# A change to a kernel

A Trainium2 kernel in raw Bass. Each change is traced through the code before it is run; then its result is given, and at the end why.

## The inputs

The reference program's inputs, by name, type and shape:

~~~text
x: float32 [16, 128, 256]
ctx_1024: float32 [16, 128, 256]
L0_xattn_Wq: float32 [256, 256]
L0_xattn_bq: float32 [256]
L0_xattn_Wk: float32 [256, 256]
L0_xattn_bk: float32 [256]
L0_xattn_Wv: float32 [256, 256]
L0_xattn_bv: float32 [256]
L0_xattn_Wo: float32 [256, 256]
L0_xattn_bo: float32 [256]
L0_ffn_wr: float32 [256, 8]
L0_ffn_br: float32 [8]
L0_ffn_w1: float32 [8, 256, 1024]
L0_ffn_b1: float32 [8, 1024]
L0_ffn_w2: float32 [8, 1024, 256]
L0_ffn_b2: float32 [8, 256]
~~~

## The kernel

This version passes the check below. Parts that the changes do not touch are left out, as marked.

~~~python
from contextlib import ExitStack
import concourse.bass as bass
from concourse import mybir
ALU = mybir.AluOpType
ACT = mybir.ActivationFunctionType
AX_X = mybir.AxisListType.X
F32 = mybir.dt.float32
F16 = mybir.dt.float16
BF16 = mybir.dt.bfloat16
I32 = mybir.dt.int32
def cross_attention_moe_kernel(nc, x, ctxT, wqT, bqT, wkT, bkT, wvT, bv, woT, bo, wr, br, w1, b1T, w2, b2, out):
    NB, S, D = x.shape
    P = 128
    KC = D // P
    HEADS = 16
    HD = D // HEADS
    HG = P // HD
    E, _, F = w1.shape
    FC = F // P
    NTOK = NB * S
    TILES = NTOK // P
    SLOTS = (NTOK + E * (P - 1)) // P
    SLOTS_W = SLOTS + SLOTS % 2
    EPS = 1e-5
    SCALE = float(HD) ** -0.5
    OUT_OF_BOUNDS = 2 * NTOK
    Y_RING = 3
    STRIP = 32
    STRIPS = P // STRIP
    PAIR = STRIP // HD
    RECORDS = 3
    AHEAD = 6
    FIRST = 10
# ... lines 34 to 40 stand in the diff
        def sb(name, shape, dt=F32):
            return ctx.enter_context(nc.sbuf_tensor(name, shape, dt))
# ... lines 43 to 47 left out
        gathered = sb("gathered", [P, SLOTS, 2 * D])
        xeT = sb("xeT", [P, 2, KC, P])
# ... lines 50 to 58 left out
        warm = sb("warm", [P, 1])
# ... lines 60 to 65 left out
        before = sb("before", [P, P], F16)
# ... lines 67 to 73 left out
        minus_half = sb("minus_half", [P, 1])
        tok_i = sb("tok_i", [P, NB], I32)
        tok1 = sb("tok1", [P, NB])
# ... lines 77 to 86 left out
        ones_pair = sb("ones_pair", [P, PAIR, STRIP])
# ... lines 88 to 94 left out
        probsT = sb("probsT", [P, STRIPS, KC * PAIR, P])
# ... lines 96 to 104 left out
        logits = sb("logits", [P, NB, E])
        best = sb("best", [P, NB])
# ... lines 107 to 112 stand in the diff
        place_hot = inputs[:, 2 * NB * D:2 * NB * D + NB * P // 2].bitcast(F16).rearrange("p (b k) -> p b k", k=P)
        hit = sb("hit", [P, NB, LATE])
        chosen = sb("chosen", [P, NB, LATE], F16)
        one_col = sb("one_col", [P, 1])
        PAD = E
        n_i = sb("n_i", [P, E], I32)
        n_sh = sb("n_sh", [P, E], I32)
        tiles = sb("tiles", [P, E])
        used = sb("used", [P, E + 1])
        used_16 = sb("used_16", [P, E])
        gap = sb("gap", [P, E])
        ends = sb("ends", [P, 4, PAD + E])
        slot_i = sb("slot_i", [P, SLOTS_W], I32)
        slot_f = sb("slot_f", [P, SLOTS_W])
        passed, passed_gap = (sb(n, [P, LATE, E]) for n in ("passed", "passed_gap"))
        slot_e = sb("slot_e", [P, SLOTS_W])
        slot_sum = sb("slot_sum", [P, SLOTS_W])
        slot_e_i = sb("slot_e_i", [P, SLOTS_W], I32)
        late_f = sb("late_f", [P, LATE])
        late_used = sb("late_used", [P, LATE])
        slot_code = sb("slot_code", [P, SLOTS_W])
        ids = sb("ids", [P, SLOTS_W])
        ids_pad = sb("ids_pad", [P, SLOTS_W])
        gather_i = sb("gather_i", [P, SLOTS_W], I32)
        scatter_i = sb("scatter_i", [P, SLOTS_W], I32)
        banks = [psum(f"bank{i}", [P, 512]) for i in range(8)]
        S_BANK, U_BANK, K_BANK, M_BANK, V_BANK = banks[0:4], banks[4], banks[5], banks[6], banks[7]
        H_BANK, Y_BANK = (banks[0:2], banks[4:6]), banks[2:4]
        records = nc.dram_tensor("records", [NTOK, 2 * D], F32).ap()
        names = """consts_pool masks_done wq_in wk_in wv_in wo_in wr_in bias_in w2_in b2_in bv_in bk_in bq_in
            bv_rep_done bv_ready bo_done ln1_stats ln1_aggr ln1_root xn_done xb_done xT_ready xT_taken q_ready q_taken qa_done
# ... lines 144 to 150 stand in the diff
        GROUPS = ((0, 1), (1, 2), (2, 4), (4, 8), (8, 12), (12, 16))
        group_of = [next(i for i, (lo, hi) in enumerate(GROUPS) if lo <= b < hi) for b in range(NB)]
        x_in = [sem(f"x_in{i}") for i in range(len(GROUPS))]
        ctx_in = [sem(f"ctx_in{i}") for i in range(len(GROUPS))]
        record_out = [sem(f"record_out{i}") for i in range(RECORDS)]
# ... lines 156 to 162 stand in the diff
            if n > 0:
                eng.wait_ge(sm[name], min(n, NB))
        block = ctx.enter_context(nc.Block())
        @block.sync
        def _(sp):
            def load_x(i):
                lo, hi = GROUPS[i]
                sp.dma_start(x_all[:, lo:hi], x[lo:hi].rearrange("b p d -> p b d")).then_inc(x_in[i], 16)
            def load_ctx(i):
                lo, hi = GROUPS[i]
                sp.dma_start(ctx_all[:, lo:hi].rearrange("p b c s -> p (b c) s"),
                             ctxT[lo:hi].rearrange("b (c p) s -> p (b c) s", p=P)).then_inc(ctx_in[i], 16)
# ... lines 175 to 192 left out
            for i in range(3, len(GROUPS)):
                load_x(i)
# ... lines 195 to 201 stand in the diff
            with nc.sync.register("slot_expert_sp") as reg:
                def load_up_weights(s):
                    sp.reg_load(reg, slot_e_i[0:1, s:s + 1])
# ... lines 205 to 207 left out
                    sp.dma_start(w1_slot[:, s % 2], w1[bass.ds(e, 1)].rearrange("o (c p) f -> p (o c) f", p=P))\
                        .then_inc(w1_in[s % 2], 16)
# ... lines 210 to 216 stand in the diff
                for s in range(EARLY, SLOTS):
                    load_up_weights(s)
        @block.gpsimd
        def _(pool):
            g = nc.gpsimd
            g.memset(ident[:], 0.0)
            g.memset(minus_half[:], -0.5)
            g.iota(iota_part_i[:], pattern=[[1, 1]], base=0, channel_multiplier=1).then_inc(sm["consts_pool"], 1)
            pool.wait_ge(sm["consts_pool"], 1)
            g.affine_select(out=ident[:], in_=ident[:], compare_op=ALU.not_equal, fill=1.0, base=0,
                            pattern=[[-1, P]], channel_multiplier=1).then_inc(sm["consts_pool"], 1)
            def attention_constants():
# ... lines 229 to 236 left out
                g.memset(ends[:], 0.0).then_inc(sm["consts_pool"], 1)
            def routing_constants():
# ... lines 239 to 246 left out
                g.iota(slot_i[:], pattern=[[1, SLOTS_W]], base=0, channel_multiplier=0).then_inc(sm["consts_pool"], 1)
# ... lines 248 to 252 left out
                g.tensor_copy(slot_f[:], slot_i[:]).then_inc(sm["consts_pool"], 1)
            def inverse_root(b, mean_var, spread, minus, root, step, aggr, steps, last):
                pool.wait_ge(sm[aggr], b + 1)
                if b >= 2:
                    pool.wait_ge(sm[last], b - 1)
                i = b % 2
                g.tensor_scalar(minus[:, i:i + 1], mean_var[:, i, 0:1], -1.0, 0.0, ALU.mult, ALU.add)
                g.tensor_scalar(spread[:, i:i + 1], mean_var[:, i, 1:2], EPS, 1.0, ALU.add, ALU.mult).then_inc(sm[steps], 1)
                pool.wait_ge(sm[steps], 6 * b + 1)
                g.tensor_tensor(root[:, i:i + 1], spread[:, i:i + 1], minus_half[:], ALU.pow).then_inc(sm[steps], 1)
                pool.wait_ge(sm[steps], 6 * b + 2)
                g.tensor_tensor(step[:, 0:1], root[:, i:i + 1], root[:, i:i + 1], ALU.mult).then_inc(sm[steps], 1)
                pool.wait_ge(sm[steps], 6 * b + 3)
                g.tensor_tensor(step[:, 1:2], step[:, 0:1], spread[:, i:i + 1], ALU.mult).then_inc(sm[steps], 1)
                pool.wait_ge(sm[steps], 6 * b + 4)
                g.tensor_scalar(step[:, 2:3], step[:, 1:2], -0.5, 1.5, ALU.mult, ALU.add).then_inc(sm[steps], 1)
                pool.wait_ge(sm[steps], 6 * b + 5)
                g.tensor_tensor(root[:, i:i + 1], root[:, i:i + 1], step[:, 2:3], ALU.mult).then_inc(sm[steps], 1)
                pool.wait_ge(sm[steps], 6 * b + 6)
            def normalize_x(b):
                inverse_root(b, mean_var1, spread1, minus1, root1, step1, "ln1_aggr", "ln1_root", "xn_done")
                wait_for(pool, "xT_ready", b - 1)
                g.tensor_scalar(xn[:, b % 2], x_all[:, b], minus1[:, b % 2:b % 2 + 1], root1[:, b % 2:b % 2 + 1],
                                ALU.add, ALU.mult).then_inc(sm["xn_done"], 1)
            def normalize_x1(b):
                inverse_root(b, mean_var2, spread2, minus2, root2, step2, "ln2_aggr", "ln2_root", "xn2_done")
                r = record[:, b % RECORDS]
                g.tensor_scalar(r[:, D:2 * D], r[:, 0:D], minus2[:, b % 2:b % 2 + 1], root2[:, b % 2:b % 2 + 1],
                                ALU.add, ALU.mult).then_inc(sm["xn2_done"], 1)
            def own_queries(b):
                pool.wait_ge(sm["q_taken"], b + 1)
# ... lines 284 to 289 left out
            def add_bo(b):
# ... lines 291 to 293 left out
                g.tensor_tensor(x_all[:, b], x_all[:, b], bo_all[:], ALU.add).then_inc(sm["xb_done"], 1)
# ... lines 295 to 297 left out
            normalize_x(1)
            pool.wait_ge(sm["masks_done"], 5)
# ... lines 300 to 305 stand in the diff
                for b in range(mid, hi):
# ... lines 307 to 313 stand in the diff
                    .then_inc(y_out[s % Y_RING], 16)
            def gather(s):
                rows = records[0:FIRST * P, :] if s < EARLY else records[:, :]
                g.indirect_dma_start(out=gathered[:, s], out_offset=None, in_=rows,
                                     in_offset=bass.IndirectOffsetOnAxis(ap=gather_i[:, s:s + 1], axis=0))\
                    .then_inc(gathered_in[s], 16)
            def wait_records(n):
                for i in range(RECORDS):
                    pool.wait_ge(record_out[i], 16 * ((n - 1 - i) // RECORDS + 1))
# ... lines 323 to 345 stand in the diff
            for s in range(SLOTS):
                scatter(s)
                if s + EARLY + AHEAD < SLOTS:
                    gather(s + EARLY + AHEAD)
            for i in range(Y_RING):
                pool.wait_ge(y_out[i], 16 * ((SLOTS - 1 - i) // Y_RING + 1))
        @block.scalar
        def _(act):
            a = nc.scalar
            def rep(v, n):
                return v.rearrange("(o n) -> o n", o=1).broadcast_to([P, n])
# ... lines 357 to 359 left out
            act.dma_start(br_sb[:], rep(br, E)).then_inc(sm["bias_in"], 16)
            act.dma_start(b1_sb[:], b1T).then_inc(sm["bias_in"], 16)
# ... lines 362 to 368 stand in the diff
                wait_for(act, "st_ready", b - 1)
                for c in range(KC):
                    for i in range(PAIR):
                        ins = a.activation(k_pair[:, b % 2, c, i], K_BANK[:, P * c:P * (c + 1)], ACT.Identity,
                                           scale=own[:, i:i + 1], bias=bk_pair[:, i, c:c + 1])
                ins.then_inc(sm["k_taken"], 1)
            def take_v(b):
                act.wait_ge(sm["v_ready"], b + 1)
                wait_for(act, "av_ready", b - 1)
# ... lines 378 to 380 left out
                ins.then_inc(sm["v_taken"], 1)
            def take_xT(b):
                act.wait_ge(sm["xT_ready"], b + 1)
                wait_for(act, "q_ready", b)
                a.copy(xnT[:], M_BANK[:, D:2 * D].rearrange("p (c s) -> p c s", c=KC)).then_inc(sm["xT_taken"], 1)
            def exps(b):
                act.wait_ge(sm["st_ready"], b + 1)
                wait_for(act, "av_ready", b)
                for j in range(STRIPS):
                    ins = a.activation(probsT[:, j].rearrange("p h k -> p (h k)"), S_BANK[j][:], ACT.Exp, scale=SCALE)
                ins.then_inc(sm["exp_done"], 1)
            def take_x2T(b):
                act.wait_ge(sm["x2T_ready"], b + 1)
                wait_for(act, "xT_ready", b + 6)
                wait_for(act, "logits_ready", b)
                a.copy(x2T[:], M_BANK[:, 0:D].rearrange("p (c s) -> p c s", c=KC)).then_inc(sm["x2T_taken"], 1)
            def take_q(b):
# ... lines 398 to 402 left out
                ins.then_inc(sm["q_taken"], 1)
# ... lines 404 to 415 left out
            def gelu(s, half, reg):
# ... lines 417 to 419 left out
                act.wait_ge(sm["hT_ready"], s * 2 + half + 1)
                for c in range(half * 4, half * 4 + 4):
# ... lines 422 to 431 stand in the diff
                exps(b)
                if b == 0:
                    take_v(1)
                    take_xT(2)
                elif live(b + 2):
                    take_q(b + 2)
                if live(b - 2):
# ... lines 439 to 459 stand in the diff
                gelu(2, 1, reg)
                act.wait_ge(sm["slots_done"], 2)
                for s in range(EARLY, SLOTS):
                    a.reg_load(reg, slot_e_i[0:1, s:s + 1])
# ... lines 464 to 466 left out
        def _(dve):
            v = nc.vector
            def masks():
                dve.wait_ge(sm["consts_pool"], 1)
                v.tensor_scalar(strip_i[:], iota_part_i[:], STRIP - 1, None, ALU.bitwise_and).then_inc(sm["masks_done"], 1)
# ... lines 472 to 481 left out
                v.tensor_tensor(own_top[:], own[:], top[:], ALU.add).then_inc(sm["masks_done"], 1)
# ... lines 483 to 486 left out
            def spread_bv():
                dve.wait_ge(sm["bv_in"], 16)
                v.tensor_copy(bv_rep[:], bv_col[:].unsqueeze(2).broadcast_to([P, KC, P])).then_inc(sm["bv_rep_done"], 1)
# ... lines 490 to 496 left out
            def stats_x1(b):
                dve.wait_ge(sm["x1_done"], b + 1)
# ... lines 499 to 510 left out
            def shift_queries(b):
                dve.wait_ge(sm["nm_ready"], b + 1)
                dve.wait_ge(sm["qa_done"], b + 1)
                for i in range(PAIR):
                    mine = q_pair[:, b % 2, i].rearrange("p c s -> p (c s)")
                    ins = v.scalar_tensor_tensor(out=mine, in0=M_BANK[:, 0:D], scalar=top[:, i:i + 1], in1=mine,
                                                 op0=ALU.mult, op1=ALU.add)
                ins.then_inc(sm["q2_done"], 1)
            def weigh(b):
                dve.wait_ge(sm["av_ready"], b + 1)
                v.reciprocal(recips[:], U_BANK[:, D:2 * D]).then_inc(sm["recip_done"], 1)
# ... lines 522 to 525 left out
            def residual(b):
# ... lines 527 to 530 left out
                v.tensor_tensor(record[:, b % RECORDS, 0:D], U_BANK[:, 0:D], x_all[:, b], ALU.add).then_inc(sm["x1_done"], 1)
# ... lines 532 to 538 left out
            def link(ins):
                n[0] += 1
                ins.then_inc(sm["table"], 1)
                dve.wait_ge(sm["table"], n[0])
            def choose(stage):
                lo, hi, _ = STAGES[stage]
# ... lines 545 to 547 left out
                dve.wait_ge(sm["logits_taken"], hi)
                link(v.tensor_tensor(logits[:, lo:hi], logits[:, lo:hi], br_sb[:].unsqueeze(1).broadcast_to(by_expert), ALU.add))
                link(v.tensor_reduce(best[:, lo:hi], logits[:, lo:hi], AX_X, ALU.max))
                link(v.tensor_tensor(keyed[:, lo:hi], logits[:, lo:hi], best[:, lo:hi].unsqueeze(2).broadcast_to(by_expert),
                                     ALU.is_equal))
                link(v.tensor_tensor(keyed[:, lo:hi], keyed[:, lo:hi], rev[:].unsqueeze(1).broadcast_to(by_expert), ALU.mult))
                link(v.tensor_reduce(key[:, lo:hi], keyed[:, lo:hi], AX_X, ALU.max))
                v.tensor_tensor(onehot[:, lo:hi], keyed[:, lo:hi], key[:, lo:hi].unsqueeze(2).broadcast_to(by_expert),
                                ALU.is_equal).then_inc(sm["onehot_done"], 1)
                dve.wait_ge(sm["onehot_done"], stage + 1)
                link(v.tensor_scalar(e_code[:, lo:hi], key[:, lo:hi], -float(TILES), float(E * TILES), ALU.mult, ALU.add))
# ... lines 559 to 566 stand in the diff
                link(v.tensor_reduce(rank[:, lo:hi], ranked[:, lo:hi], AX_X, ALU.add))
                link(v.tensor_copy(rank_i[:, lo:hi], rank[:, lo:hi]))
# ... lines 569 to 575 stand in the diff
                by_place = [P, mid - lo, P]
                v.tensor_tensor(place_hot[:, lo:mid], iota_row[:].unsqueeze(1).broadcast_to(by_place),
                                place[:, lo:mid].unsqueeze(2).broadcast_to(by_place), ALU.is_equal)\
                    .then_inc(sm["place_hot_dve"], 1)
# ... lines 580 to 595 stand in the diff
                                     ends[:, 3, PAD:].unsqueeze(1).broadcast_to(by_slot), ALU.is_ge))
                v.tensor_reduce(slot_e[:, first:last], past, AX_X, ALU.add)
                link(v.tensor_tensor(past_gap, past, gap[:].unsqueeze(1).broadcast_to(by_slot), ALU.mult))
                link(v.tensor_reduce(slot_sum[:, first:last], past_gap, AX_X, ALU.add))
                v.tensor_scalar(slot_e_i[:, first:last], slot_e[:, first:last], float(E - 1), None, ALU.min)\
# ... lines 601 to 606 stand in the diff
                link(v.tensor_scalar(used_16[:], used[:, 1:E + 1], float(TILES), None, ALU.add))
                link(v.tensor_scalar(late_f[:], slot_f[:, EARLY:SLOTS], -float(EARLY), None, ALU.add))
                link(v.tensor_scalar(late_used[:], late_f[:], used[:, 0:1], None, ALU.add))
            def choose_tokens(stage):
# ... lines 611 to 666 stand in the diff
                    v.tensor_copy(xeT[:, s % 2], V_BANK[:, 0:D].rearrange("p (c s) -> p c s", c=KC))\
                        .then_inc(sm["xeT_taken"], 1)
                def add_b2(s):
                    v.reg_load(reg, slot_e_i[0:1, s:s + 1])
                    e = nc.s_assert_within(v.snap(reg), 0, E - 1)
                    dve.wait_ge(gathered_in[s], 16)
                    v.tensor_tensor(gathered[:, s, 0:D], gathered[:, s, 0:D], b2_sb[:, bass.ds(e * D, D)], ALU.add)\
                        .then_inc(sm["b2_done"], 1)
                def finish(s):
# ... lines 676 to 678 left out
                        dve.wait_ge(y_out[s % Y_RING], s // Y_RING * 16)
                    v.tensor_tensor(y_sb[:, s % Y_RING], gathered[:, s, 0:D], Y_BANK[s % 2][:, 0:D], ALU.add)\
# ... lines 681 to 699 stand in the diff
                take_xe(3)
                add_b2(3)
                finish(2)
                take_xe(4)
                for s in range(EARLY, SLOTS):
                    if s + 2 < SLOTS:
                        take_xe(s + 2)
                    if s + 1 < SLOTS:
# ... lines 708 to 710 left out
        def _(pe):
            t = nc.tensor
            def scores(b):
                pe.wait_ge(sm["q_taken"], b + 1)
                pe.wait_ge(sm["k_taken"], b + 1)
                wait_for(pe, "exp_done", b)
                for c in range(KC):
                    for j in range(STRIPS):
                        rows = slice(STRIP * j, STRIP * (j + 1))
# ... lines 720 to 725 stand in the diff
                wait_for(pe, "x1_done", b)
# ... lines 727 to 729 left out
                for c in range(KC):
                    for i in range(PAIR):
                        for j in range(STRIPS):
# ... lines 733 to 750 stand in the diff
            def project_k(b):
                if b == 0:
# ... lines 753 to 759 stand in the diff
                                       start=(c == 0), stop=(c == KC - 1))
                ins.then_inc(sm["k_ready"], 1)
            def turn_peaks(b):
# ... lines 763 to 765 left out
                for c in range(KC):
                    ins = t.transpose(M_BANK[:, P * c:P * (c + 1)], peaks[:, c], ident[:])
                ins.then_inc(sm["nm_ready"], 1)
            def project_v(b):
                if b == 0:
                    pe.wait_ge(sm["wv_in"], 16)
                wait_for(pe, "q_taken", b + 1)
# ... lines 773 to 793 left out
            def turn_x1(b):
                pe.wait_ge(sm["xn2_done"], b + 1)
                wait_for(pe, "q2_done", b + 3)
                wait_for(pe, "xT_taken", b + 5)
                wait_for(pe, "x2T_taken", b)
                for c in range(KC):
                    ins = t.transpose(M_BANK[:, P * c:P * (c + 1)], record[:, b % RECORDS, D + P * c:D + P * (c + 1)], ident[:])
                ins.then_inc(sm["x2T_ready"], 1)
            def project_q(b):
# ... lines 803 to 805 left out
                wait_for(pe, "v_taken", b)
                wait_for(pe, "q_taken", b)
# ... lines 808 to 812 left out
            def project_o(b):
                pe.wait_ge(sm["o_done"], b + 1)
                for c in range(KC):
                    ins = t.matmul(U_BANK[:, 0:D], oT[:, c], wo_sb[:, c], start=(c == 0), stop=(c == KC - 1))
                ins.then_inc(sm["y_ready"], 1)
# ... lines 818 to 829 left out
            def count_ranks(stage, bank):
                lo, hi, _ = STAGES[stage]
                m = hi - lo
                pe.wait_ge(sm["onehot_done"], stage + 1)
                t.matmul(bank[:, 0:(m + 1) * E], before[:], onehot[:, lo:hi + 1].rearrange("p b e -> p (b e)"), start=True, stop=False)
                for b in range(hi):
                    later = max(b + 1 - lo, 0)
                    ins = t.matmul(bank[:, later * E:(m + 1) * E], ones[:],
                                   onehot[:, b:b + 1].broadcast_to([P, m + 1 - later, E]), start=False, stop=(b == hi - 1))
                ins.then_inc(sm["rank_ready"], 1)
# ... lines 840 to 846 stand in the diff
                for b in range(hi):
                    ins = t.matmul(bank[:, 0:last - first], place_hot[:, b], chosen[:, b, 0:last - first],
                                   start=(b == 0), stop=(b == hi - 1))
# ... lines 850 to 855 stand in the diff
                if b == 1:
                    project_q(2)
                if live(b - 1):
# ... lines 859 to 886 stand in the diff
                    turn_x(2)
                    project_bv()
                elif live(b + 3):
# ... lines 890 to 903 stand in the diff
                for c in range(KC):
                    ins = t.transpose(V_BANK[:, P * c:P * (c + 1)], gathered[:, s, D + P * c:D + P * (c + 1)], ident[:])
                ins.then_inc(sm["xeT_ready"], 1)
            def up(s, halves=(0, 1)):
                if halves[0] == 0:
                    pe.wait_ge(w1_in[s % 2], (s // 2 + 1) * 16)
# ... lines 910 to 917 stand in the diff
                for f in range(halves[0] * 4, halves[-1] * 4 + 4):
                    for c in range(KC):
                        ins = t.matmul(H_BANK[s % 2][f // 4][:, P * (f % 4):P * (f % 4 + 1)],
                                       w1_slot[:, s % 2, c, P * f:P * (f + 1)], xeT[:, s % 2, c],
                                       start=(c == 0), stop=(c == KC - 1))
                    if f % 4 == 3:
                        ins.then_inc(sm["hT_ready"], 1)
            def down(s, reg, halves=(0, 1)):
                if halves[0] == 0:
                    t.reg_load(reg, slot_e_i[0:1, s:s + 1])
# ... lines 928 to 939 left out
            with nc.tensor.register("slot_expert_0") as reg0, nc.tensor.register("slot_expert_1") as reg1:
                pe.wait_ge(sm["w2_in"], 16 * E)
# ... lines 942 to 958 stand in the diff
                down(2, reg0)
                turn_xe(3)
                up(3)
                turn_xe(4)
                for s in range(EARLY, SLOTS):
                    if s + 1 < SLOTS:
                        up(s + 1)
                    if s + 2 < SLOTS:
                        turn_xe(s + 2)
                    down(s, (reg0, reg1)[s % 2])
def kernel(x, ctx_1024, L0_xattn_Wq, L0_xattn_bq, L0_xattn_Wk, L0_xattn_bk, L0_xattn_Wv, L0_xattn_bv, L0_xattn_Wo,
# ... lines 970 to 974 left out
    E, F = np.asarray(L0_ffn_b1).shape
# ... lines 976 to 993 left out
~~~

## The check

Each version is built for the chip and then run in the instruction-level simulator with its race detector on. The run must end, and the outputs must be finite and agree with the reference within bounds. A version can fail by a data race, a semaphore race, a deadlock, NaN or inf, wrong values, a read of memory that it has not written, or a refusal by the build. The simulator fills memory that was never written with NaN and refuses most reads of bytes that still belong to an earlier tile.

## Change 1, to the kernel above

~~~diff
--- before.py
+++ after.py
@@ -34,7 +34,6 @@
     EARLY = 3
     LATE = SLOTS - EARLY
     WARM = 20
-    LAST = NB + 4
     assert FIRST * P - E * (P - 1) > (EARLY - 1) * P
     assert S == P and D == KC * P and E * TILES == P
     with ExitStack() as ctx:
@@ -107,6 +106,8 @@
         keyed = sb("keyed", [P, NB, E])
         key = sb("key", [P, NB])
         onehot = sb("onehot", [P, NB + 1, E], F16)
+        early_ranks = sb("early_ranks", [P, (FIRST + 1) * E])
+        fold_4, fold_2 = sb("fold_4", [P, EARLY, E // 2]), sb("fold_2", [P, EARLY, E // 4])
         ranked = sb("ranked", [P, NB, E])
         rank, place, e_code, code = (sb(n, [P, NB]) for n in ("rank", "place", "e_code", "code"))
         rank_i, tile_i, place_i = (sb(n, [P, NB], I32) for n in ("rank_i", "tile_i", "place_i"))
@@ -144,7 +145,7 @@
             k_ready k_taken v_ready v_taken s_ready max_done nm_ready q2_done st_ready exp_done av_ready recip_done o_done
             y_ready x1_done ln2_stats ln2_aggr ln2_root xn2_done x2T_ready x2T_taken logits_ready logits_taken
             onehot_done rank_ready rank_taken places_done place_hot_dve place_hot_pool chosen_done table
-            ids_ready ids_taken index_done slots_done
+            table_pool rank_saved tiles_done codes_done ids_ready ids_taken gather_ready scatter_ready slots_done
             xeT_ready xeT_taken hT_ready gelu_done ye_ready ye_done
             b2_done""".split()
         sm = {n: sem(n) for n in names}
@@ -156,7 +157,8 @@
         w1_in = [sem("w1_in0"), sem("w1_in1")]
         gathered_in = [sem(f"gathered_in{i}") for i in range(SLOTS)]
         y_out = [sem(f"y_out{i}") for i in range(Y_RING)]
-        STAGES = ((0, FIRST, 6), (FIRST, NB, 13))
+        STAGES = ((0, FIRST, FIRST), (FIRST, NB, 13))
+        RANKS, IDS = (K_BANK[:, D + P:], M_BANK), (V_BANK, M_BANK)
         def live(b):
             return 0 <= b < NB
         def wait_for(eng, name, n):
@@ -195,7 +197,7 @@
                 load_ctx(i)
             sp.dma_start(b2_sb[:], b2.rearrange("(o n) -> o n", o=1).broadcast_to([P, E * D])).then_inc(sm["b2_in"], 16)
             load_down_weights(0)
-            for b in range(FIRST + 3):
+            for b in range(FIRST + 2):
                 save_record(b)
                 if b + 1 < E:
                     load_down_weights(b + 1)
@@ -210,7 +212,7 @@
                 sp.wait_ge(sm["slots_done"], 1)
                 load_up_weights(0)
                 load_up_weights(1)
-                for b in range(FIRST + 3, NB):
+                for b in range(FIRST + 2, NB):
                     save_record(b)
                 load_up_weights(2)
                 sp.wait_ge(sm["slots_done"], 2)
@@ -300,6 +302,42 @@
             own_queries(0)
             normalize_x(2)
             routing_constants()
+            n_pool = [0]
+            def link(ins):
+                n_pool[0] += 1
+                ins.then_inc(sm["table_pool"], 1)
+                pool.wait_ge(sm["table_pool"], n_pool[0])
+            def fold(out, in_):
+                link(g.tensor_tensor(fold_4[:], in_[:, :, 0:4], in_[:, :, 4:8], ALU.add))
+                link(g.tensor_tensor(fold_2[:], fold_4[:, :, 0:2], fold_4[:, :, 2:4], ALU.add))
+                link(g.tensor_tensor(out, fold_2[:, :, 0], fold_2[:, :, 1], ALU.add))
+            def name_early_slots():
+                by_slot = [P, EARLY, E]
+                index = slot_f[:, 0:EARLY]
+                past, past_gap = passed[:, 0:EARLY], passed_gap[:, 0:EARLY]
+                pool.wait_ge(sm["tiles_done"], 1)
+                g.tensor_scalar(gap[:], tiles[:], -1.0, float(TILES), ALU.mult, ALU.add)
+                link(g.tensor_tensor(ends[:, 0, PAD:], tiles[:], used[:, 0:E], ALU.subtract))
+                for k, shift in enumerate((1, 2, 4)):
+                    link(g.tensor_tensor(ends[:, k + 1, PAD:], ends[:, k, PAD:], ends[:, k, PAD - shift:PAD + E - shift], ALU.add))
+                for s in range(EARLY):
+                    ins = g.tensor_scalar(past[:, s], ends[:, 3, PAD:], float(s), 1.0, ALU.is_le, ALU.mult)
+                link(ins)
+                fold(slot_e[:, 0:EARLY], past)
+                g.tensor_scalar(slot_e_i[:, 0:EARLY], slot_e[:, 0:EARLY], float(E - 1), 0.0, ALU.min, ALU.add)\
+                    .then_inc(sm["slots_done"], 1)
+                link(g.tensor_tensor(past_gap, past, gap[:].unsqueeze(1).broadcast_to(by_slot), ALU.mult))
+                fold(slot_sum[:, 0:EARLY], past_gap)
+                link(g.tensor_tensor(slot_code[:, 0:EARLY], slot_sum[:, 0:EARLY], index, ALU.add))
+            def choose_early_tokens():
+                by_slot = [P, FIRST, EARLY]
+                pool.wait_ge(sm["codes_done"], 1)
+                for s in range(EARLY):
+                    ins = g.tensor_scalar(hit[:, 0:FIRST, s], code[:, 0:FIRST], slot_code[:, s:s + 1], one_col[:],
+                                          ALU.is_equal, ALU.mult)
+                link(ins)
+                g.tensor_tensor(chosen[:, 0:FIRST, 0:EARLY], hit[:, 0:FIRST, 0:EARLY],
+                                tok1[:, 0:FIRST].unsqueeze(2).broadcast_to(by_slot), ALU.mult).then_inc(sm["chosen_done"], 1)
             def place_rows(stage):
                 lo, hi, mid = STAGES[stage]
                 pool.wait_ge(sm["places_done"], stage + 1)
@@ -307,7 +345,7 @@
                     g.tensor_scalar(place_hot[:, b], iota_row[:], place[:, b:b + 1], one_col[:], ALU.is_equal, ALU.mult)\
                         .then_inc(sm["place_hot_pool"], 1)
             def scatter(s):
-                pool.wait_ge(sm["index_done"], 2 if s < EARLY else 4)
+                pool.wait_ge(sm["scatter_ready"], 1 if s < EARLY else 2)
                 pool.wait_ge(sm["ye_done"], s + 1)
                 g.indirect_dma_start(out=out[:, :], out_offset=bass.IndirectOffsetOnAxis(ap=scatter_i[:, s:s + 1], axis=0),
                                      in_=y_sb[:, s % Y_RING], in_offset=None, bounds_check=NTOK - 1, oob_is_err=False)\
@@ -323,23 +361,25 @@
             for b in range(NB):
                 if live(b + 3):
                     normalize_x(b + 3)
+                if b == FIRST + 4:
+                    name_early_slots()
+                    choose_early_tokens()
+                if b == FIRST + 5:
+                    pool.wait_ge(sm["ids_taken"], 1)
+                    link(g.tensor_scalar(gather_i[:, 0:EARLY], ids[:, 0:EARLY], -1.0, 0.0, ALU.add, ALU.max))
+                    wait_records(FIRST)
+                    pool.wait_ge(sm["x1_done"], 2 * EARLY)
+                    for s in range(EARLY):
+                        gather(s)
                 if live(b - 2):
                     normalize_x1(b - 2)
                 if live(b + 1):
                     own_queries(b + 1)
                 add_bo(b)
-                if b == NB - 2:
-                    place_rows(0)
-            pool.wait_ge(sm["index_done"], 1)
-            wait_records(FIRST)
-            pool.wait_ge(sm["x1_done"], 2 * EARLY)
-            gather(0)
-            gather(1)
             normalize_x1(NB - 2)
-            gather(2)
             normalize_x1(NB - 1)
             place_rows(1)
-            pool.wait_ge(sm["index_done"], 3)
+            pool.wait_ge(sm["gather_ready"], 1)
             wait_records(NB)
             for s in range(EARLY, EARLY + AHEAD):
                 gather(s)
@@ -362,7 +402,7 @@
             act.dma_start(bv_col[:], bv.rearrange("(c p) -> p c", p=P), allow_slow_non_contiguous=True).then_inc(sm["bv_in"], 16)
             def take_logits(b):
                 act.wait_ge(sm["logits_ready"], b + 1)
-                bank = K_BANK[:, 0:E] if b < NB - 1 else M_BANK[:, D:D + E]
+                bank = (K_BANK if b < NB - 1 else M_BANK)[:, D:D + E]
                 a.copy(logits[:, b], bank).then_inc(sm["logits_taken"], 1)
             def take_k(b):
                 act.wait_ge(sm["k_ready"], b + 1)
@@ -422,10 +462,21 @@
                     ins = a.activation(hT[:, s % 2, c], H_BANK[s % 2][c // 4][:, P * (c % 4):P * (c % 4 + 1)], ACT.Gelu,
                                        bias=b1_sb[:, bass.ds(e * FC + c, 1)])
                 ins.then_inc(sm["gelu_done"], 1)
+            def take_xe(s):
+                act.wait_ge(sm["xeT_ready"], s + 1)
+                a.copy(xeT[:, s % 2], V_BANK[:, 0:D].rearrange("p (c s) -> p c s", c=KC)).then_inc(sm["xeT_taken"], 1)
             for b in range(NB):
                 if b == 1:
                     take_q(2)
                     take_xT(3)
+                if live(b - 3):
+                    take_logits(b - 3)
+                if b == FIRST + 3:
+                    act.wait_ge(sm["rank_ready"], 1)
+                    a.copy(early_ranks[:], RANKS[0][:, 0:(FIRST + 1) * E]).then_inc(sm["rank_saved"], 1)
+                if b == FIRST + 5:
+                    act.wait_ge(sm["ids_ready"], 1)
+                    a.copy(ids[:, 0:EARLY], IDS[0][:, 0:EARLY]).then_inc(sm["ids_taken"], 1)
                 if live(b + 1) and b > 0:
                     take_k(b + 1)
                     take_v(b + 1)
@@ -439,21 +490,22 @@
                     take_x2T(b - 2)
                 if live(b + 3) and b > 0:
                     take_xT(b + 3)
-                if live(b - 3):
-                    take_logits(b - 3)
+            a.activation(warm[:], minus_half[:], ACT.Gelu)
             take_logits(NB - 3)
+            take_xe(0)
+            take_xe(1)
             take_x2T(NB - 2)
-            take_logits(NB - 2)
             act.wait_ge(sm["bias_in"], 16 * 3)
             with nc.scalar.register("slot_expert_act") as reg:
                 act.wait_ge(sm["slots_done"], 1)
                 a.reg_load(reg, slot_e_i[0:1, 0:1])
                 gelu(0, 0, reg)
+                take_logits(NB - 2)
+                take_x2T(NB - 1)
                 gelu(0, 1, reg)
-                take_x2T(NB - 1)
+                take_logits(NB - 1)
                 a.reg_load(reg, slot_e_i[0:1, 1:2])
                 gelu(1, 0, reg)
-                take_logits(NB - 1)
                 gelu(1, 1, reg)
                 a.reg_load(reg, slot_e_i[0:1, 2:3])
                 gelu(2, 0, reg)
@@ -559,8 +611,14 @@
             def find_places(stage, bank):
                 lo, hi, mid = STAGES[stage]
                 m = hi - lo
-                dve.wait_ge(sm["rank_ready"], stage + 1)
+                if stage == 0:
+                    dve.wait_ge(sm["rank_saved"], 1)
+                else:
+                    dve.wait_ge(sm["rank_ready"], stage + 1)
                 link(v.tensor_scalar(n_i[:], bank[:, m * E:(m + 1) * E], float((P - 1) * stage), None, ALU.add))
+                if stage == 0:
+                    link(v.tensor_scalar(n_sh[:], n_i[:], 7, None, ALU.logical_shift_right))
+                    v.tensor_copy(tiles[:], n_sh[:]).then_inc(sm["tiles_done"], 1)
                 v.tensor_tensor(ranked[:, lo:hi], bank[:, 0:m * E].rearrange("p (b e) -> p b e", e=E), onehot[:, lo:hi],
                                 ALU.mult).then_inc(sm["rank_taken"], 1)
                 dve.wait_ge(sm["rank_taken"], stage + 1)
@@ -569,7 +627,7 @@
                 link(v.tensor_scalar(place_i[:, lo:hi], rank_i[:, lo:hi], P - 1, None, ALU.bitwise_and))
                 v.tensor_copy(place[:, lo:hi], place_i[:, lo:hi]).then_inc(sm["places_done"], 1)
                 link(v.tensor_scalar(tile_i[:, lo:hi], rank_i[:, lo:hi], 7, None, ALU.logical_shift_right))
-                link(v.tensor_tensor(code[:, lo:hi], tile_i[:, lo:hi], e_code[:, lo:hi], ALU.add))
+                v.tensor_tensor(code[:, lo:hi], tile_i[:, lo:hi], e_code[:, lo:hi], ALU.add).then_inc(sm["codes_done"], 1)
             def place_rows(stage):
                 lo, hi, mid = STAGES[stage]
                 dve.wait_ge(sm["places_done"], stage + 1)
@@ -580,16 +638,13 @@
             def count_tiles(stage):
                 link(v.tensor_scalar(n_sh[:], n_i[:], 7, None, ALU.logical_shift_right))
                 link(v.tensor_copy(tiles[:], n_sh[:]))
-                if stage == 0:
-                    v.tensor_scalar(gap[:], tiles[:], -1.0, float(TILES), ALU.mult, ALU.add)
-                else:
-                    v.tensor_tensor(gap[:], used_16[:], tiles[:], ALU.subtract)
+                v.tensor_tensor(gap[:], used_16[:], tiles[:], ALU.subtract)
                 link(v.tensor_tensor(ends[:, 0, PAD:], tiles[:], used[:, 0:E], ALU.subtract))
                 for k, shift in enumerate((1, 2, 4)):
                     link(v.tensor_tensor(ends[:, k + 1, PAD:], ends[:, k, PAD:], ends[:, k, PAD - shift:PAD + E - shift], ALU.add))
             def name_slots(stage):
                 first, last = ((0, EARLY), (EARLY, SLOTS))[stage]
-                index, base = ((slot_f[:, 0:EARLY], slot_f[:, 0:EARLY]), (late_f[:], late_used[:]))[stage]
+                index, base = late_f[:], late_used[:]
                 by_slot = [P, last - first, E]
                 past, past_gap = passed[:, 0:last - first], passed_gap[:, 0:last - first]
                 link(v.tensor_tensor(past, index.unsqueeze(2).broadcast_to(by_slot),
@@ -601,6 +656,7 @@
                     .then_inc(sm["slots_done"], 1)
                 link(v.tensor_tensor(slot_code[:, first:last], slot_sum[:, first:last], base, ALU.add))
             def keep_used():
+                dve.wait_ge(sm["chosen_done"], 1)
                 link(v.tensor_tensor(used[:, 0:E], ends[:, 3, PAD:], tiles[:], ALU.subtract))
                 link(v.tensor_scalar(used[:, 0:E], used[:, 0:E], -1.0, float(EARLY), ALU.mult, ALU.add))
                 link(v.scalar_tensor_tensor(out=used[:, 0:E], in0=used[:, 0:E], scalar=0.0, in1=tiles[:], op0=ALU.max, op1=ALU.min))
@@ -611,56 +667,51 @@
                 _, hi, _ = STAGES[stage]
                 first, last = ((0, EARLY), (EARLY, SLOTS))[stage]
                 by_slot = [P, hi, last - first]
-                if stage > 0:
-                    dve.wait_ge(sm["ids_ready"], stage)
+                dve.wait_ge(sm["ids_ready"], stage)
+                dve.wait_ge(sm["codes_done"], stage + 1)
                 link(v.tensor_tensor(hit[:, 0:hi, 0:last - first], code[:, 0:hi].unsqueeze(2).broadcast_to(by_slot),
                                      slot_code[:, first:last].unsqueeze(1).broadcast_to(by_slot), ALU.is_equal))
                 v.tensor_tensor(chosen[:, 0:hi, 0:last - first], hit[:, 0:hi, 0:last - first],
                                 tok1[:, 0:hi].unsqueeze(2).broadcast_to(by_slot), ALU.mult).then_inc(sm["chosen_done"], 1)
-            def take_ids(stage, bank):
+            def take_ids(bank):
+                dve.wait_ge(sm["ids_ready"], 2)
+                v.tensor_copy(ids[:, EARLY:SLOTS], bank[:, 0:LATE]).then_inc(sm["ids_taken"], 1)
+                dve.wait_ge(sm["ids_taken"], 2)
+                v.tensor_scalar(gather_i[:, EARLY:SLOTS], ids[:, EARLY:SLOTS], -1.0, 0.0, ALU.add, ALU.max)\
+                    .then_inc(sm["gather_ready"], 1)
+            def spread_ids(stage):
                 first, last = ((0, EARLY), (EARLY, SLOTS))[stage]
-                dve.wait_ge(sm["ids_ready"], stage + 1)
-                v.tensor_copy(ids[:, first:last], bank[:, 0:last - first]).then_inc(sm["ids_taken"], 1)
                 dve.wait_ge(sm["ids_taken"], stage + 1)
-                v.tensor_scalar(gather_i[:, first:last], ids[:, first:last], -1.0, 0.0, ALU.add, ALU.max)\
-                    .then_inc(sm["index_done"], 1)
                 link(v.tensor_scalar(ids_pad[:, first:last], ids[:, first:last], 0.0, float(OUT_OF_BOUNDS), ALU.is_equal, ALU.mult))
                 v.scalar_tensor_tensor(out=scatter_i[:, first:last], in0=ids[:, first:last], scalar=-1.0,
-                                       in1=ids_pad[:, first:last], op0=ALU.add, op1=ALU.add).then_inc(sm["index_done"], 1)
+                                       in1=ids_pad[:, first:last], op0=ALU.add, op1=ALU.add).then_inc(sm["scatter_ready"], 1)
             for b in range(NB):
                 maxima(b)
                 if b == 0:
                     stats_x(3)
-                if b == NB - 2:
-                    find_places(0, V_BANK)
-                if b == NB - 1:
-                    place_rows(0)
                 shift_queries(b)
                 if b == 0:
                     dve.wait_ge(sm["bv_ready"], 1)
                     dve.wait_ge(sm["bias_in"], 16 * 3)
                     v.tensor_tensor(bo_all[:], U_BANK[:, 0:D], bo_sb[:], ALU.add).then_inc(sm["bo_done"], 1)
-                if b == NB - 1:
-                    choose_tokens(0)
                 if live(b - 1):
                     weigh(b - 1)
                 if live(b + 4):
                     stats_x(b + 4)
-                if b == NB - 3:
+                if b == FIRST + 2:
                     choose(0)
-                if b == NB - 2:
-                    count_tiles(0)
-                if b == NB - 1:
-                    take_ids(0, V_BANK)
+                if b == FIRST + 3:
+                    find_places(0, early_ranks)
+                if b == FIRST + 4:
+                    place_rows(0)
                 if live(b - 1):
                     residual(b - 1)
                     stats_x1(b - 1)
-                if b == NB - 2:
-                    name_slots(0)
+            keep_used()
+            spread_ids(0)
             weigh(NB - 1)
             residual(NB - 1)
             stats_x1(NB - 1)
-            keep_used()
             with nc.vector.register("slot_expert_dve") as reg:
                 def take_xe(s):
                     dve.wait_ge(sm["xeT_ready"], s + 1)
@@ -681,19 +732,18 @@
                         .then_inc(sm["ye_done"], 1)
                 dve.wait_ge(sm["b2_in"], 16)
                 dve.wait_ge(sm["slots_done"], 1)
-                take_xe(0)
-                take_xe(1)
                 add_b2(0)
                 add_b2(1)
                 take_xe(2)
                 choose(1)
-                find_places(1, M_BANK)
+                find_places(1, RANKS[1])
                 place_rows(1)
                 count_tiles(1)
                 name_slots(1)
                 choose_tokens(1)
+                take_ids(IDS[1])
                 finish(0)
-                take_ids(1, M_BANK)
+                spread_ids(1)
                 add_b2(2)
                 finish(1)
                 dve.wait_ge(sm["slots_done"], 2)
@@ -720,6 +770,12 @@
                         ins = t.matmul(S_BANK[j][:, PAIR * P * c:PAIR * P * (c + 1)], q_whole[rows, b % 2, c],
                                        k_pair[rows, b % 2, c].rearrange("p i k -> p (i k)"), start=True, stop=True)
                 ins.then_inc(sm["s_ready"], 1)
+            def sum_probs():
+                for i in range(PAIR):
+                    for j in range(STRIPS):
+                        ins = t.matmul(U_BANK[STRIP * j:STRIP * (j + 1), D:2 * D], ones_pair[:, i],
+                                       probsT[:, j, i::PAIR], start=(i == 0), stop=(i == PAIR - 1))
+                return ins
             def weigh_values(b):
                 pe.wait_ge(sm["exp_done"], b + 1)
                 pe.wait_ge(sm["v_taken"], b + 1)
@@ -733,18 +789,14 @@
                             two = v_pair[:, b % 2, c, j, PAIR * i:PAIR * (i + 1)].rearrange("p m d -> p (m d)")
                             t.matmul(U_BANK[STRIP * j:STRIP * (j + 1), P * c:P * (c + 1)], two, probsT[:, j, PAIR * c + i],
                                      start=(i == 0), stop=(i == PAIR - 1))
-                for i in range(PAIR):
-                    for j in range(STRIPS):
-                        ins = t.matmul(U_BANK[STRIP * j:STRIP * (j + 1), D:2 * D], ones_pair[:, i],
-                                       probsT[:, j, i::PAIR], start=(i == 0), stop=(i == PAIR - 1))
-                ins.then_inc(sm["av_ready"], 1)
+                sum_probs().then_inc(sm["av_ready"], 1)
             def route(b):
                 pe.wait_ge(sm["x2T_taken"], b + 1)
-                wait_for(pe, "k_taken", b + 5)
+                wait_for(pe, "k_taken", b + 4)
                 wait_for(pe, "logits_taken", b)
                 if b == 0:
                     pe.wait_ge(sm["wr_in"], 16)
-                bank = K_BANK[:, 0:E] if b < NB - 1 else M_BANK[:, D:D + E]
+                bank = (K_BANK if b < NB - 1 else M_BANK)[:, D:D + E]
                 for c in range(KC):
                     ins = t.matmul(bank, x2T[:, c], wr_sb[:, c], start=(c == 0), stop=(c == KC - 1))
                 ins.then_inc(sm["logits_ready"], 1)
@@ -753,7 +805,9 @@
                     pe.wait_ge(sm["wk_in"], 16)
                 pe.wait_ge(ctx_in[group_of[b]], 16)
                 wait_for(pe, "k_taken", b)
-                wait_for(pe, "logits_taken", b - 4)
+                wait_for(pe, "logits_taken", b - 3)
+                if b == FIRST + 4:
+                    pe.wait_ge(sm["rank_saved"], 1)
                 for m in range(KC):
                     for c in range(KC):
                         ins = t.matmul(K_BANK[:, P * m:P * (m + 1)], wk_sb[:, c, P * m:P * (m + 1)], ctx_all[:, b, c],
@@ -840,7 +894,10 @@
             def name_tokens(stage, bank):
                 lo, hi, mid = STAGES[stage]
                 first, last = ((0, EARLY), (EARLY, SLOTS))[stage]
-                pe.wait_ge(sm["rank_taken"], stage + 1)
+                if stage == 0:
+                    pe.wait_ge(sm["v_taken"], NB)
+                else:
+                    pe.wait_ge(sm["rank_taken"], 2)
                 pe.wait_ge(sm["place_hot_dve"], stage + 1)
                 pe.wait_ge(sm["place_hot_pool"], sum(h - m for _, h, m in STAGES[:stage + 1]))
                 pe.wait_ge(sm["chosen_done"], stage + 1)
@@ -850,6 +907,12 @@
                 ins.then_inc(sm["ids_ready"], 1)
             for b in range(NB):
                 scores(b)
+                if b == FIRST + 3:
+                    count_ranks(0, RANKS[0])
+                if live(b - 3):
+                    route(b - 3)
+                if b == FIRST + 5:
+                    name_tokens(0, IDS[0])
                 if b == 0:
                     project_v(0)
                     turn_x(1)
@@ -859,28 +922,18 @@
                     weigh_values(b - 1)
                 if b == 1:
                     turn_x(3)
-                if b == NB - 2:
-                    pe.wait_ge(sm["q_taken"], NB)
-                    count_ranks(0, V_BANK)
                 if live(b + 1):
                     project_k(b + 1)
                 turn_peaks(b)
                 if b == 0:
                     project_q(1)
                 elif live(b + 1):
-                    if b == NB - 2:
-                        pe.wait_ge(sm["rank_taken"], 1)
                     project_v(b + 1)
                 shifted_scores(b)
-                if b == NB - 1:
-                    pe.wait_ge(sm["v_taken"], NB)
-                    name_tokens(0, V_BANK)
                 if b == 0:
                     project_v(1)
                 if live(b + 2) and b > 0:
                     project_q(b + 2)
-                if live(b - 3):
-                    route(b - 3)
                 if live(b - 2):
                     turn_x1(b - 2)
                 if b == 0:
@@ -890,14 +943,12 @@
                     turn_x(b + 3)
                 if live(b - 1):
                     project_o(b - 1)
+            route(NB - 3)
             weigh_values(NB - 1)
-            route(NB - 3)
-            turn_x1(NB - 2)
-            project_o(NB - 1)
-            route(NB - 2)
             def turn_xe(s):
                 pe.wait_ge(gathered_in[s], 16)
                 if s == 0:
+                    pe.wait_ge(sm["v_taken"], NB)
                     pe.wait_ge(sm["ids_taken"], 1)
                 if s > 0:
                     pe.wait_ge(sm["xeT_taken"], s)
@@ -910,8 +961,6 @@
                     pe.wait_ge(sm["xeT_taken"], s + 1)
                     if s >= 2:
                         pe.wait_ge(sm["gelu_done"], (s - 1) * 2)
-                    if s == 0:
-                        pe.wait_ge(sm["exp_done"], NB)
                     if s == 1:
                         pe.wait_ge(sm["x1_done"], NB)
                         pe.wait_ge(sm["logits_taken"], NB - 1)
@@ -942,17 +991,22 @@
                 pe.wait_ge(sm["slots_done"], 1)
                 turn_xe(0)
                 turn_xe(1)
-                up(0)
+                up(0, (0,))
+                turn_x1(NB - 2)
+                project_o(NB - 1)
+                up(0, (1,))
+                route(NB - 2)
                 turn_x1(NB - 1)
-                up(1)
+                up(1, (0,))
+                route(NB - 1)
+                up(1, (1,))
                 turn_xe(2)
-                route(NB - 1)
                 down(0, reg0, (0,))
                 pe.wait_ge(sm["logits_taken"], NB)
-                count_ranks(1, M_BANK)
+                count_ranks(1, RANKS[1])
                 down(0, reg0, (1,))
                 up(2, (0,))
-                name_tokens(1, M_BANK)
+                name_tokens(1, IDS[1])
                 up(2, (1,))
                 down(1, reg1)
                 pe.wait_ge(sm["slots_done"], 2)
~~~

### Trace

1. The hunks in order.
- `LAST` goes. `early_ranks` (88 fp32), `fold_4` and `fold_2` arrive.
- `index_done` splits into `gather_ready` and `scatter_ready`; `table_pool`, `rank_saved`, `tiles_done`, `codes_done` are new.
- STAGES[0] becomes (0,10,10). RANKS is (K_BANK from column 384, M_BANK); IDS is (V_BANK, M_BANK).
- SP saves 12 records before `slots_done` instead of 13.
- Pool takes over early slot naming, early token choice and early `gather_i`, and moves its early gathers into the loop.
- ACT moves logits to columns 256:264, saves ranks, copies ids, and does `take_xe` 0 and 1 and a Gelu warm-up.
- DVE loses these parts and gains `keep_used` and `spread_ids` after the loop.
- PE moves `route`, `count_ranks(0)` and `name_tokens(0)`, and interleaves `up` halves with the tail.

2. Shapes. NB=16, E=8, P=128, D=256, SLOTS=(2048+1016)//128=23, LATE=20. RANKS[0] is 128 columns wide and (10+1)·8=88 fits. Logits at 256:264, K at 0:256 and ranks at 384:472 are disjoint. SBUF grows by 352+48+24 bytes per partition before padding, which is small.

3. Does a start in K_BANK spoil an open group? The Trainium skill's PSUM page says a first matmul clears the bits of the whole bank for its quadrants. Every group there (`project_k`, `route`, `count_ranks`, and `up` for odd slots) runs to its stop before the next begins on PE, and data is not cleared. Finished columns survive.

4. Can PE write K_BANK while ACT reads it? PE at b=13: `scores(13)` waits `k_taken` 14. On ACT, `take_logits(9)` precedes `take_k(13)`, and the ScalarE queue is strict FIFO, so both reads are over. Then come `count_ranks(0)` and `route(10)`. ACT at b=13 runs `take_logits(10)` first, needing `logits_ready` 11 from `route(10)`, and only then copies `early_ranks`. PE's next K_BANK write is `project_k(14)`, behind `logits_taken` 11 and `rank_saved` 1. No overlap at b=13.

5. The ordinary trip, b=7: `route(4)` waits `k_taken` 8 and `logits_taken` 4; `project_k(8)` waits `logits_taken` 5. The bounds `b + 4` and `b - 3` match the move. `route(4)` needs `x2T_taken` 5, given by ACT at b=6 after PE's `turn_x1(4)` at b=6. No cycle.

6. Is the first routing chain acyclic? `choose(0)` on DVE at b=12 waits `logits_taken` 10, which ACT gives early at b=12. PE at b=13 waits `onehot_done` 1. DVE at b=13 waits `rank_saved`, then gives `tiles_done` and `codes_done` before `residual(12)`. Pool at b=14 waits on those and gives `slots_done` 1 and `chosen_done` 1. DVE at b=14 gives `place_hot_dve` 1. PE at b=15 needs `v_taken` 16 (ACT, b=14), these two, and `place_hot_pool` 0. Every wait points backwards.

7. Values in Pool's naming. `past` is `ends <= s`, the same as the removed `index >= ends`. `fold` sums eight columns as 4+4, 2+2, 1+1, each step linked. `gap` is 16 − tiles; `slot_code` is the sum of gaps plus s. The min with 7 goes to int32 exactly. `gap` itself is not linked, but later Pool instructions are, and each Q7 core serves its own 16 partitions in order, with no partition crossing. All operands are SBUF, so Pool touches no PSUM.

8. Who writes `used` before Pool reads it? The initial fill is in lines left out; the old stage 0 also read it. `ends` is zeroed by Pool's own memset, so the PAD columns are present. `one_col` and `tok1` fills lie in left-out lines.

9. Write-after-read between Pool and DVE. `keep_used` now begins with a wait on `chosen_done` 1, Pool's last instruction of the naming, so rewriting `used`, `tiles`, `gap`, `passed` or `ends` comes after Pool's reads. `choose_tokens(1)` waits `ids_ready` 1, so PE has finished reading early `chosen`.

10. Two engines now increment `slots_done`, `chosen_done`, `ids_taken` and `xeT_taken`. DVE waits `slots_done` 1 before `name_slots(1)`, and `chosen_done` 1 in `keep_used`. For `ids_taken`, `spread_ids(0)` waits 1 before DVE's copy. For `xeT_taken`, PE's `turn_xe(2)` waits 2 before DVE's `take_xe(2)` can see `xeT_ready` 3. Each second increment is ordered after the first.

11. V_BANK: ids stand in columns 0:3 after `name_tokens(0)`. No `project_v` follows at b=15, and `turn_xe(0)` waits `ids_taken` 1 and `v_taken` 16. The early gathers wait `wait_records(10)`, which is 64, 48, 48 on the ring semaphores, and `x1_done` 6.

12. Record ring: `residual(15)` should need record 12, now saved after `slots_done` 1 and the first two weight loads. `slots_done` comes from Pool at b=14 and `normalize_x1(12)` follows there. Waits inside `load_up_weights` are left out; nothing printed closes a cycle.

13. The tail. `up(0)` lost its `exp_done` wait, yet `weigh_values(15)` earlier on PE waits `exp_done` 16 before S banks are reused. `up(1)` keeps `x1_done` 16 and `logits_taken` 15, covering U_BANK and K_BANK. ACT order: xe 0, xe 1, x2T 14, gelu(0,0), logits 14, x2T 15, gelu(0,1), logits 15. PE order: turn_xe 0 and 1, up(0,0), turn_x1 14, project_o 15, up(0,1), route 14, turn_x1 15, up(1,0), route 15. Each ACT item finds its producer already reachable; `up(1,(0,))` needs logits 14, before which ACT needs only gelu(0,0). No deadlock.

14. M_BANK at the end: `route(15)` waits `x2T_taken` 16, `count_ranks(1)` waits `logits_taken` 16, and `name_tokens(1)` waits `rank_taken` 2, after DVE's read. `place_hot_pool` must reach 3 and Pool gives batches 13 to 15. `take_ids` before `finish(0)` needs only PE's `name_tokens(1)`, which does not depend on `finish(0)`.

15. Weighing: no printed line yields a fault. The riskiest new access is ACT's read of `RANKS[0]` in a bank that PE keeps using; `pe.wait_ge(sm["rank_saved"], 1)`, together with `take_logits(10)` running first, closes it. The residual risk is in unseen waits and constant fills. The forecast is a pass.

Verdict before the run: it passes the check (chance of passing: 83 in 100).

### Result

The version passed the check. It also gave the right result on a Trainium2 chip.

## Why change 1 passed

A near version failed with a data race:

~~~text
PsumBankConflict: PSUM bank conflict (core 0): PE WRITE(bank5) and the earlier Activation READ(bank5) both use PSUM bank 5, partitions 0-31, and nothing orders them: the earlier instruction is Activation instruction #61 and engine PE is only synchronized with Activation instructions through #59.
Prior Instruction I-1476 : ACT TensorCopy wait:S[logits_ready]>=1 out=[dt.float32@logits_set:[[128, 128], [1, 8]]] in=[dt.float32@bank5_set+256:[[512, 128], [1, 8]]]  update:S[logits_taken]++1
[cut]
~~~

From that version to this one (the hunks that bear on the fault; 12 others are left out):

~~~diff
--- before.py
+++ after.py
@@ -798,4 +806,7 @@
                 pe.wait_ge(ctx_in[group_of[b]], 16)
                 wait_for(pe, "k_taken", b)
+                wait_for(pe, "logits_taken", b - 3)
+                if b == FIRST + 4:
+                    pe.wait_ge(sm["rank_saved"], 1)
                 for m in range(KC):
                     for c in range(KC):
~~~

Moving `route(b - 3)` ahead of `project_k(b + 1)` is where it could most easily break: both write K_BANK (bank 5) and ACT reads the logits out of it. At b = 3, `route(0)` comes first, ACT's `take_logits(0)` then reads columns 256:264, and `project_k(4)` writes columns 0:256. Its `k_taken` 4 comes from ACT's b = 2, so it does not cover that read; `wait_for(pe, "logits_taken", b - 3)`, here 1, does.

The near version has no such wait. Its message names ACT's read at `bank5_set+256` with `logits_ready` 1, and PE ordered only through #59, not #61. The PE writer is not named; likely it is `project_k(4)`. The rule is in the message and in the Trainium skill's PSUM page: two engines may not touch one bank and quadrant unordered, disjoint columns included.

In the old kernel `route(b - 3)` came after `project_k(b + 1)`, so `b - 4` sufficed; the move makes the bound one tighter. `rank_saved`, awaited in `project_k(14)`, does the same for ACT's copy of the ranks. The chip run of this version was right.

The trace in hindsight. The forecast was right. Step 5 decided it: `project_k(8)` waits `logits_taken` 5, the bound the near version lacks; step 4 did the same for the ranks. Step 13 is false at "ACT needs only gelu(0,0)": `take_logits(NB - 3)`, both `take_xe` calls, `take_x2T(NB - 2)` and the `bias_in` and `slots_done` waits also precede `take_logits(NB - 2)`. Their producers come earlier on PE, or are not held by it, so no cycle follows. Step 1 is loose where DVE "gains" `keep_used`: the old kernel already called it after the loop, and the change moves the call ahead of `weigh(NB - 1)` and adds the wait on `chosen_done` at its head. Steps 8 and 12 rested on left-out lines (the first fill of `used`, `one_col` and `tok1`; the waits in `load_up_weights`); the pass settles those doubts.

To carry over. When a matmul into a shared PSUM bank is moved ahead of another PE write to that bank, recount the wait on the other engine's read: the bound may have to be one tighter, even where the columns are disjoint.
